# A change to a kernel

A Trainium2 kernel in raw Bass. Each change is traced through the code before it is run; then its result is given, and at the end why.

## The inputs

From the reference program:

~~~python
kernel_name = 'mk_gnn_ffn_d2_gnn_r32_17fb08'
~~~

The reference program's inputs, by name, type and shape:

~~~text
x: float32 [3125, 256]
src: int32 [50000]
dst: int32 [50000]
edge_type_64: int32 [50000]
L0_gnn_W: float32 [256, 256]
L0_gnn_a_src: float32 [8, 32]
L0_gnn_a_dst: float32 [8, 32]
L0_gnn_bias: float32 [256]
L0_ffn_Wr: float32 [256, 8]
L0_ffn_br: float32 [8]
L0_ffn_W1: float32 [8, 256, 512]
L0_ffn_b1: float32 [8, 512]
L0_ffn_W2: float32 [8, 512, 256]
L0_ffn_b2: float32 [8, 256]
L0_ffn_gamma: float32 [256]
L0_ffn_beta: float32 [256]
L1_gnn_query_emb: float32 [256]
L1_gnn_Wq: float32 [256, 256]
L1_gnn_bq: float32 [256]
L1_gnn_Wk: float32 [256, 256]
L1_gnn_bk: float32 [256]
L1_gnn_Wv: float32 [256, 256]
L1_gnn_bv: float32 [256]
L1_gnn_rel_w: float32 [64, 64]
L1_gnn_Wo: float32 [256, 256]
L1_gnn_bo: float32 [256]
L1_gnn_gamma: float32 [256]
L1_gnn_beta: float32 [256]
L1_ffn_router_w: float32 [32, 256]
L1_ffn_router_b: float32 [32]
L1_ffn_W1: float32 [32, 256, 64]
L1_ffn_b1: float32 [32, 64]
L1_ffn_W2: float32 [32, 64, 256]
L1_ffn_b2: float32 [32, 256]
~~~

## The kernel

This version passes the check below. Parts that the changes do not touch are left out, as marked.

~~~python
from contextlib import ExitStack
import numpy as np
import concourse.bass as bass
from concourse import mybir
F32 = mybir.dt.float32
BF16 = mybir.dt.bfloat16
I32 = mybir.dt.int32
U32 = mybir.dt.uint32
ALU = mybir.AluOpType
ACT = mybir.ActivationFunctionType
AX_X = mybir.AxisListType.X
P = 128
# ... lines 13 to 23 left out
BATCH = 16
STEPS = -(-(TILES + WIN - 1) // (2 * BATCH)) * 2 * BATCH
# ... lines 26 to 39 left out
class Chain:
    def __init__(self, eng, sem, count=0):
        self.eng, self.sem, self.count, self.at = eng, sem, count, None
    def enter(self, i, per, trips, first=0):
        self.entered, self.per, self.trips = self.count, per, trips
        self.at = None if isinstance(i, int) else self.count + (i * per if not first else i * per - first * per)
    def leave(self):
        assert self.count - self.entered == self.per, (self.sem, self.count - self.entered, self.per)
        if self.at is not None:
            self.count, self.at = self.entered + self.per * self.trips, None
    def value(self):
        return self.count if self.at is None else self.at + (self.count - self.entered)
# ... lines 52 to 75 left out
def allocate(ctx, nc, k):
    def dram(name, shape, dt):
        return nc.dram_tensor(name, shape, dt).ap()
    def sb(name, shape, dt=F32):
        return ctx.enter_context(nc.sbuf_tensor(name, shape, dt))
    k.dve_steps = ctx.enter_context(nc.semaphore("dve_steps"))
# ... lines 82 to 85 left out
    k.edge_rows = dram("edge_rows", [TROWS, 3 * P], I32)
# ... lines 87 to 91 left out
    k.step_win = dram("step_win", [1, STEPS], I32)
# ... lines 93 to 105 left out
    k.src_col = sb("src_col", [P, STEPS], I32)
    k.win_row = sb("win_row", [1, STEPS + BATCH], I32)
# ... lines 108 to 114 left out
def steps_of_edges(nc, k, a):
    with ExitStack() as ctx:
        def sb(name, shape, dt=F32):
            return ctx.enter_context(nc.sbuf_tensor(name, shape, dt))
        def sem(name):
            return ctx.enter_context(nc.semaphore(name))
        tiles = sb("tiles", [TP, TC, 3, P], I32)
        ends_i = sb("ends_i", [TP, 2, TC], I32)
# ... lines 123 to 133 left out
        tile_i = sb("tile_i", [SP, SC], I32)
        win_f = sb("win_f", [SP, SC])
        win_i = sb("win_i", [SP, SC], I32)
        win_x = sb("win_x", [SP, SC])
        rows = sb("rows", [SP, SC, 3, P], I32)
# ... lines 139 to 164 left out
        def _(pool):
# ... lines 166 to 213 left out
            for c4 in range(SC):
                pool.indirect_dma_start(out=rows[:, c4, :, :].rearrange("p a e -> p (a e)"), out_offset=None,
                                        in_=k.edge_rows[:, :],
                                        in_offset=bass.IndirectOffsetOnAxis(ap=tile_i[:, c4:c4 + 1], axis=0)
                                        ).then_inc(gathered, 16)
        @block.vector
        def _(v):
# ... lines 221 to 274 left out
            c.inc(v.tensor_copy(k.src_col[:, :], ps_b[:, 0:STEPS]))
# ... lines 276 to 306 left out
        def _(sp):
            for j, name in enumerate(("dst", "src", "edge_type_64")):
# ... lines 309 to 314 left out
            for j, name in enumerate(("dst", "src", "edge_type_64")):
# ... lines 316 to 357 left out
        self.before, self.turns = k.ln_rounds + turn + 1, turns
# ... lines 359 to 380 left out
def project_first(nc, k, a):
    with ExitStack() as ctx:
        def sb(name, shape, dt=F32):
            return ctx.enter_context(nc.sbuf_tensor(name, shape, dt))
        def ps(name, shape):
            return ctx.enter_context(nc.psum_tensor(name, shape, F32))
        def sem(name):
            return ctx.enter_context(nc.semaphore(name))
# ... lines 389 to 426 left out
        def _(sp):
# ... lines 428 to 433 left out
            def trip(i):
                for n, (lo, hi) in enumerate(LOTS):
                    wait(sp, h_ready, i * UNR + hi)
                    sp.dma_start(k.h_rows[bass.ds((i * UNR + lo) * P, (hi - lo) * P), :]
# ... lines 438 to 442 left out
        def _(v):
# ... lines 444 to 451 left out
            def trip(i):
                c.enter(i, Norm.LINKS, WROUNDS - 1, first=1)
# ... lines 454 to 479 left out
                act.copy(h[:, j, :], ps_h[j % 2][:, :]).then_inc(h_copied, 1)
                wait(act, h_copied, i * UNR + (j + 1))
                act.copy(ad[:, i * UNR + j, :], h[:, j, R0:RW]).then_inc(h_ready, 1)
            h_copied = sem("h0_copied")
            def trip(i):
                norm.on_scalar(act, i, k.eps)
                turn(i, 0)
                for j in range(1, UNR):
                    turn(i, j)
                    take(i, j - 1)
                take(i, UNR - 1)
            rounds(act, WROUNDS, trip)
        @block.tensor
        def _(pe):
            pe.wait_ge(loaded, all_loaded)
            for c in range(DC):
                for dc in range(DC):
                    mm = pe.transpose(ps_w[:, dc, c * P:(c + 1) * P], w[:, c, dc * P:(dc + 1) * P], k.ident[:, :])
            mm.then_inc(wt, 1)
            pe.wait_ge(abl, 4)
            for dc in range(DC):
                for c in range(DC):
                    mm = pe.matmul(ps_a[:, dc, :], w[:, c, dc * P:(dc + 1) * P],
                                   ablk[:, c, :, :].rearrange("p j h -> p (j h)"),
                                   start=(c == 0), stop=(c == DC - 1))
            mm.then_inc(wt, 1)
            pe.wait_ge(wxr, 2)
            def turn(i, j):
                wait(pe, normed, i * UNR + (j + 1))
                if j >= 2:
                    wait(pe, xt_ready, i * UNR + (j - 1))
                else:
                    wait(pe, xt_ready, i * UNR)
                for c in range(DC):
                    mm = pe.transpose(ps_t[j % 2][:, c, :], xn[:, j, c * P:(c + 1) * P], k.ident[:, :])
                mm.then_inc(turned, 1)
            def multiply(i, j):
                wait(pe, xt_ready, i * UNR + (j + 1))
                wait(pe, h_ready, i * UNR + max(j - 1, 0))
                for c in range(DC):
                    mm = pe.matmul(ps_h[j % 2][:, :], xt[:, j, c, :], wx[:, c, :], start=(c == 0), stop=(c == DC - 1))
                mm.then_inc(mm_done, 1)
            def trip(i):
                turn(i, 0)
                for j in range(1, UNR):
                    turn(i, j)
                    multiply(i, j - 1)
                multiply(i, UNR - 1)
            rounds(pe, WROUNDS, trip)
class Layer:
    def __init__(self, H, F, R, ring, messages, sums, values):
        self.H, self.F, self.R = H, F, R
        self.ring = ring
        self.messages, self.sums, self.values = messages, sums, values
        self.value_column = self.R // (2 * D) * D
        self.PH = BATCH * H
FIRST = Layer(H0, F0, R0, 3, (0, R0), (D, R0), (0, D))
SECOND = Layer(H1, F1, R1, 2, (D - H1, R1), (0, H1), (H1, H1 + D))
GROUP = 4
GROUPS = BATCH // GROUP
BATCHES = STEPS // BATCH
QP = 2
PAIRS = BATCH // QP
def edges(nc, k, L, ctx, accs):
    H, F, PH = L.H, L.F, L.PH
    first = L is FIRST
    mlo, mhi = L.messages
    MW = mhi - mlo
    hsel, hselT, mask, cuts = ((k.hsel8, k.hselT8, k.mask8, k.step_cut8) if first
                               else (k.hsel4, k.hselT4, k.mask4, k.step_cut4))
    rows_of = k.h_rows if first else k.kv_rows
    n = "e0_" if first else "e1_"
    def sb(name, shape, dt=F32):
        return ctx.enter_context(nc.sbuf_tensor(n + name, shape, dt))
    def ps(name, shape):
        return ctx.enter_context(nc.psum_tensor(n + name, shape, F32))
    def sem(name):
        return ctx.enter_context(nc.semaphore(n + name))
    R = L.ring
    two = range(2)
# ... lines 560 to 566 stand in the diff
    HOTS = 4 if first else 2
    of_dst = [sb(f"of_dst{b}", [P, GROUP, P]) for b in range(HOTS)]
    sc = sb("scores", [P, BATCH, H])
    sc2 = sb("scores2", [P, P // H, H])
    fwd = sb("fwd", [PH, P])
    bwd = sb("bwd", [PH, P])
    diff = sb("diff", [PH, P])
    prob = sb("prob", [P, P])
    tip = sb("tip", [P, 2, BATCH])
    run = [sb(f"run{b}", [H, BATCH + 1]) for b in ring]
    join_back = sb("join_back", [H, BATCH])
    back = sb("back", [H, BATCH + 1])
    ctxt = sb("ctxt", [H, 2, BATCH])
    new_max = sb("new_max", [H, 1])
    fall = sb("fall", [H, 1])
    factor = sb("factor", [H, 1])
    diag = sb("diag", [H, H])
    node0 = sb("node0", [H, P])
# ... lines 585 to 594 stand in the diff
    ps_tip = ps_t[0:H, A:A + 2 * BATCH]
    ps_ctx = ps_t[0:PH, A + 2 * BATCH:A + 4 * BATCH]
    ps_fac = ps_t[:, A + 4 * BATCH:A + 4 * BATCH + H]
    if first:
        look = ps("look", [P, BANK])[:, 0:3 * PH].rearrange("p (s j h) -> p s j h", j=3, h=H)
    else:
        typ = [sb(f"typ{b}", [F1, BATCH * P], BF16) for b in ring]
        to_typ = sb("to_typ", [F1, BATCH * P], BF16)
        prod = [sb(f"prod{b}", [P, QP, H * F]) for b in two]
        ps_q = [ps(f"query{b}", [P, QP, D]) for b in two]
        ps_r = [ps(f"relation{b}", [P, BANK])[:, 0:QP * F].rearrange("p (s f) -> p s f", f=F) for b in two]
# ... lines 606 to 612 stand in the diff
    if not first:
        rel_copied = sem("rel_copied")
        rel_added = sem("rel_added")
        BY_POOL = (1, 3, 5, 7)
        rel_sb = sb("relations", [P, QP, F])
    look_used = sem("look_used")
    scored = sem("scored")
    sc_turned = sem("sc_turned")
    tips = sem("tips")
    tips_by_head = sem("tips_by_head")
    fall_ready = sem("fall_ready")
    factor_ready = sem("factor_ready")
    ctx_ready = sem("ctx_ready")
    ctx_back = sem("ctx_back")
    diff_ready = sem("diff_ready")
    prob_ready = sem("prob_ready")
    prob_turned = sem("prob_turned")
    prob_in_rows = sem("prob_in_rows")
    msg_ready = sem("msg_ready")
    hot_ready = sem("hot_ready")
    BY_ACT = range(2, GROUPS) if first else range(GROUPS)
    summed = sem("summed")
    added = sem("added")
    AHEAD = R * BATCH
    ROWS_IN = 16 * BATCH // PARTS
    KR = 16 if first else 32
    block = ctx.enter_context(nc.Block())
    plo = D if first else D - H
    def windows(eng, name):
        sets = []
        def load(m):
            regs = [eng.alloc_register(f"{n}{name}{len(sets)}_{s}") for s in range(BATCH)]
            sets.append(regs)
            eng.load(regs, k.win_row[0:1, bass.ds(m * BATCH, BATCH)])
            return [eng.snap(r, donate=True, min_val=0, max_val=WIN - 1) for r in regs]
        return load
    def after(i, b, d):
        return i + (b + d) // R, (b + d) % R
    def periods(eng, body, first_of, last, chain=None, per=0):
        assert first_of % R == 0
        trips = (last + 1 - first_of) // R
        with eng.Fori(0, trips) as i:
            if chain:
                chain.enter(i, per * R, trips)
            for b in ring:
                body(i + first_of // R if first_of else i, b)
            if chain:
                chain.leave()
        for m in range(first_of + trips * R, last + 1):
            body(m // R, m % R)
    @block.sync
    def _(sp):
        def load_rel(m, b):
            sp.dma_start(rel[b][:, :], k.step_rel[bass.ds(m * BATCH, BATCH), :].rearrange("s e -> (s e)")
                         .partition_broadcast(P)).then_inc(rel_in[b], 16)
            if not first:
                sp.dma_start(typ[b][:, :], k.step_typ[bass.ds(m * BATCH, BATCH), :].rearrange("s e -> (s e)")
                             .partition_broadcast(F1)).then_inc(rel_in[b], 16)
        def load_cut(m, b):
            sp.dma_start(cut[b][:, :], cuts[bass.ds(m * BATCH, BATCH), :, :].rearrange("s h e -> (s h) e")
                         ).then_inc(cut_in[b], 16)
        def refill(i, b):
            m = i * R + b
            sp.wait_ge(diff_ready, m - R + 1)
            load_rel(m, b)
            load_cut(m, b)
        for b in ring:
            load_rel(b, b)
            load_cut(b, b)
        periods(sp, refill, R, BATCHES - 1)
        sp.wait_ge(diff_ready, BATCHES - R + 1)
        load_rel(BATCHES, BATCHES % R)
    @block.gpsimd
# ... lines 686 to 692 stand in the diff
        pool.memset(ctxt[:, :, :], NEG).then_inc(summed, AHEAD)
# ... lines 694 to 708 stand in the diff
            for q in chosen:
                at = slice(q * QP, (q + 1) * QP)
                pool.wait_ge(rows_in[b][q * PARTS // PAIRS], (i + 1) * ROWS_IN)
                pool.wait_ge(rel_copied, (i * R + (b - 1)) * len(BY_POOL) + (BY_POOL.index(q) + 1))
                pool.tensor_tensor(keys[:, at, :, :], keys[:, at, :, :],
                                   rel_sb[:, :, :].unsqueeze(2).to_broadcast([P, QP, H, F]), ALU.add
                                   ).then_inc(rel_added, 1)
        def refill(i, b):
            if not first:
                add_relations(*after(i, b, 1), BY_POOL[:-1])
            for q in range(GROUPS):
                pool.wait_ge(summed, (i * R + b) * BATCH + ((q + 1) * GROUP + AHEAD))
                gather(i + 1, b, q)
                if q == 0 and not first:
                    add_relations(*after(i, b, 1), BY_POOL[-1:])
# ... lines 724 to 730 stand in the diff
    def _(v):
        c = k.chain_on(v)
        def masks(i, b):
            v.wait_ge(rel_in[b], (i + 1) * KR)
            if not first:
                v.tensor_scalar(to_typ[:, :], typ[b][:, :], k.iota_col[0:F1, 0:1], None, ALU.is_equal)
            v.tensor_scalar(to_dst[b][:, :], rel[b][:, :], k.iota_col[:, 0:1], None, ALU.is_equal
                            ).then_inc(masks_ready, 1)
        def scores_first(i, b):
            v.wait_ge(looked, i * R + (b + 1))
            v.wait_ge(rows_in[b][0], (i + 1) * ROWS_IN)
            c.link(v.tensor_reduce(sc[:, :, :], look.rearrange("p s j h -> p s h j"), AX_X, ALU.add))
            c.link(v.tensor_tensor(sc[:, :, :], sc[:, :, :], g[b][:, :, D:D + H], ALU.add))
            v.scalar_tensor_tensor(out=sc2[:, 0:BATCH, :], in0=sc[:, :, :], scalar=0.2, in1=sc[:, :, :],
                                   op0=ALU.mult, op1=ALU.max).then_inc(scored, 1)
        def scores_second(i, b, q, m=None, w=None, adds=()):
            pooled = m is not None and q in BY_POOL
            at = slice(q * QP, (q + 1) * QP)
            keys = g[b][:, at, 0:D].rearrange("p s (h f) -> p s h f", h=H)
            v.wait_ge(looked, (i * R + b) * PAIRS + (q + 1))
            v.wait_ge(rows_in[b][q * PARTS // PAIRS], (i + 1) * ROWS_IN)
            if pooled:
                add(m, adds[:1], w)
                v.wait_ge(rel_added, m * len(BY_POOL) + (BY_POOL.index(q) + 1))
            else:
                c.inc(v.tensor_tensor(keys, keys, ps_r[q % 2].unsqueeze(2).to_broadcast([P, QP, H, F]), ALU.add))
                add(m, adds[:1], w)
                c.wait()
            v.tensor_tensor(prod[q % 2][:, :, :], g[b][:, at, 0:D], ps_q[q % 2][:, :, :], ALU.mult
                            ).then_inc(look_used, 1)
            add(m, adds[1:], w)
            v.wait_ge(look_used, (i * R + b) * PAIRS + (q + 3))
            v.tensor_reduce(sc2[:, at, :], prod[q % 2][:, :, :].rearrange("p s (h f) -> p s h f", h=H), AX_X, ALU.add
                            ).then_inc(scored, 1)
        def scans(b, ini_f, ini_b):
            c.inc(v.tensor_tensor_scan(fwd[:, :], cut[b][:, 0:P], ps_t[0:PH, 0:P], ini_f, ALU.add, ALU.max))
            c.link(v.tensor_tensor_scan(bwd[:, ::-1], cut[b][:, P:0:-1], ps_t[0:PH, P - 1::-1], ini_b,
                                        ALU.add, ALU.max))
        def step_maxima(i, b):
            m = i * R + b
            v.wait_ge(sc_turned, m + 1)
            v.wait_ge(cut_in[b], (i + 1) * 16)
            c.inc(v.tensor_copy(join_back[:, :], k.joined[0:H, 2, bass.ds(m * BATCH, BATCH)]))
            scans(b, NEG, NEG)
            v.tensor_scalar(tip[0:PH, 0, :], mask[:, :], fwd[:, P - 1:P], None, ALU.mult)
            v.tensor_scalar(tip[0:PH, 1, :], mask[:, :], bwd[:, 0:1], None, ALU.mult).then_inc(tips, 1)
        def across_steps(i, b):
            m = i * R + b
            before = run[(b - 1) % R]
            v.wait_ge(tips_by_head, m + 1)
            c.inc(v.tensor_copy(run[b][:, 0:1], before[:, BATCH:BATCH + 1]))
            c.inc(v.tensor_tensor_scan(run[b][:, 1:BATCH + 1], k.joined[0:H, 1, bass.ds(m * BATCH, BATCH)],
                                       ps_tip[:, 0:BATCH], before[:, BATCH:BATCH + 1], ALU.add, ALU.max))
            c.link(v.tensor_tensor_scan(back[:, BATCH - 1::-1], join_back[:, BATCH - 1::-1],
                                        ps_tip[:, 2 * BATCH - 1:BATCH - 1:-1], NEG, ALU.add, ALU.max))
            c.inc(v.tensor_tensor(ctxt[:, 0, :], run[b][:, 0:BATCH], k.joined[0:H, 0, bass.ds(m * BATCH, BATCH)],
                                  ALU.add))
            c.link(v.tensor_tensor(ctxt[:, 1, :], back[:, 1:BATCH + 1],
                                   k.joined[0:H, 0, bass.ds(m * BATCH + 1, BATCH)], ALU.add))
            c.link(v.tensor_tensor(new_max[:, :], back[:, 0:1], ctxt[:, 0, 0:1], ALU.max))
            v.tensor_scalar(fall[:, :], ctxt[:, 0, 0:1], new_max[:, 0:1], -80.0, ALU.subtract, ALU.max
                            ).then_inc(fall_ready, 1)
            v.tensor_scalar(node0[:, :], k.iota_row[0:H, :], rel[b][0:H, 0:1], None, ALU.is_equal)
        def factors(i, b):
            v.wait_ge(factor_ready, i * R + (b + 1))
            v.scalar_tensor_tensor(out=diag[:, :], in0=k.ident[0:H, 0:H], scalar=factor[:, 0:1],
                                   in1=k.ident[0:H, 0:H], op0=ALU.mult, op1=ALU.subtract).then_inc(ctx_ready, 1)
        def differences(i, b, m=0, w=None, adds=()):
            v.wait_ge(ctx_back, i * R + (b + 1))
            c.inc(v.tensor_tensor(ini2[:, :, :], ps_ctx.rearrange("p (j s) -> p j s", j=2),
                                  mask[:, :].unsqueeze(1).to_broadcast([PH, 2, BATCH]), ALU.mult))
            add(m, adds[0:1], w)
            c.wait()
            c.inc(v.tensor_copy(fac[:, :], ps_fac))
            c.inc(v.tensor_reduce(ini[:, :], ini2[:, :, :], AX_X, ALU.add))
            add(m, adds[1:2], w)
            c.wait()
            scans(b, ini[:, 0:1], ini[:, 1:2])
            add(m, adds[2:3], w)
            c.link(v.tensor_tensor(fwd[:, :], fwd[:, :], bwd[:, :], ALU.max))
            v.tensor_tensor(diff[:, :], ps_t[0:PH, 0:P], fwd[:, :], ALU.subtract).then_inc(diff_ready, 1)
        def rescale(m, w):
            v.wait_ge(added, m * BATCH + NB)
            for acc in accs:
                sums = acc[:, w[0], L.sums[0]:L.sums[1]]
                vals = acc[:, w[0], L.values[0]:L.values[1]].rearrange("p (h f) -> p h f", h=H)
                c.inc(v.scalar_tensor_tensor(out=sums, in0=fac[:, :], scalar=1.0, in1=sums,
                                             op0=ALU.add, op1=ALU.mult))
                c.inc(v.scalar_tensor_tensor(out=vals, in0=fac[:, :].unsqueeze(2).to_broadcast([P, H, F]), scalar=1.0,
                                             in1=vals, op0=ALU.add, op1=ALU.mult))
            c.wait()
        def hot(i, b, q):
            ins = v.tensor_tensor(of_dst[q % HOTS][:, :, :], k.iota_row[:, :].unsqueeze(1).to_broadcast([P, GROUP, P]),
                                  k.rel_col[:, bass.ds((i * R + b) * BATCH + q * GROUP, GROUP)].unsqueeze(2)
                                  .to_broadcast([P, GROUP, P]), ALU.is_equal)
            if q in BY_ACT:
                ins.then_inc(hot_ready, 1)
        def values(i, b, q, half):
            if q == half == 0:
                v.wait_ge(prob_in_rows, i * R + (b + 1))
            lo = q * GROUP + half * GROUP // 2
            steps = slice(lo, lo + GROUP // 2)
            vals = g[b][:, steps, 0:D].rearrange("p s (h f) -> p s h f", h=H)
            pr = g[b][:, steps, plo:plo + H]
            ins = v.tensor_tensor(vals, vals, pr.unsqueeze(3).to_broadcast([P, GROUP // 2, H, F]), ALU.mult)
            if half:
                ins.then_inc(hot_ready, 1)
        def make(i, b, q):
            hot(i, b, q)
            if q not in BY_ACT:
                values(i, b, q, 0)
                values(i, b, q, 1)
        def add(m, steps, w):
            for s in steps:
                v.wait_ge(summed, m * BATCH + (s + 1 + AHEAD))
                v.wait_ge(added, m * BATCH + (s + NB + 1 - len(accs)))
                acc = accs[s % len(accs)]
                v.tensor_tensor(acc[:, w[s], :], acc[:, w[s], :], psm[s % NB], ALU.add).then_inc(added, 1)
        load_windows = windows(v, "dve_w")
        def period(i, b):
            m = i * R + b
            i1, b1 = after(i, b, 1)
            if first:
                scores_first(i1, b1)
                hot(i, b, 0)
                w = load_windows(m)
                rescale(m, w)
                values(i, b, 0, 0)
                values(i, b, 0, 1)
                step_maxima(i1, b1)
                make(i, b, 1)
                across_steps(i1, b1)
                add(m, [0], w)
                hot(i, b, 2)
                add(m, [1], w)
                factors(i1, b1)
                add(m, [2], w)
                hot(i, b, 3)
                add(m, [3], w)
                masks(*after(i, b, 2))
                add(m, range(4, 8), w)
                differences(i1, b1, m, w, [8, 9, 10])
                add(m, range(11, BATCH), w)
            else:
                hot(i, b, 0)
                hot(i, b, 1)
                w = load_windows(m)
                rescale(m, w)
                for q in range(PAIRS):
                    if q == 5:
                        hot(i, b, 2)
                    scores_second(i1, b1, q, m, w, range(2 * q - 6, 2 * q - 4) if q >= 3 else ())
                hot(i, b, 3)
                step_maxima(i1, b1)
                add(m, [10], w)
                across_steps(i1, b1)
                add(m, [11, 12], w)
                factors(i1, b1)
# ... lines 889 to 894 stand in the diff
        for acc in accs:
            c.link(v.memset(acc[:, :, :], 0.0))
        if first:
            scores_first(0, 0)
        else:
            for q in range(PAIRS):
                scores_second(0, 0, q)
        step_maxima(0, 0)
        across_steps(0, 0)
        factors(0, 0)
        differences(0, 0)
        masks(*after(0, 0, 1))
        periods(v, period, 0, BATCHES - 2, c, 15 + 2 * len(accs) + (2 if first else PAIRS - len(BY_POOL)))
        m, i, b = BATCHES - 1, (BATCHES - 1) // R, (BATCHES - 1) % R
        w = load_windows(m)
        rescale(m, w)
        for q in range(GROUPS):
            make(i, b, q)
            if q or not first:
                lo = (q - first) * GROUP
                add(m, range(lo, lo + GROUP), w)
        if first:
            add(m, range(BATCH - GROUP, BATCH), w)
    @block.scalar
    def _(act):
        def values(i, b, q):
            for s in range(q * GROUP, (q + 1) * GROUP):
                for h in range(H):
                    lo = L.value_column + h * F
                    x = g[b][:, s, lo:lo + F]
                    ins = act.activation(x, x, ACT.Copy, scale=g[b][:, s, plo + h:plo + h + 1])
            ins.then_inc(msg_ready, 1)
        def fall_factor(m):
            act.wait_ge(fall_ready, m + 1)
            act.activation(factor[:, :], fall[:, :], ACT.Exp).then_inc(factor_ready, 1)
        def probabilities(m, b):
            act.wait_ge(diff_ready, m + 1)
            act.activation(prob[0:PH, :], diff[:, :], ACT.Exp).then_inc(prob_ready, 1)
            act.wait_ge(prob_turned, m + 1)
            act.copy(g[b][:, :, plo:plo + H],
                     ps_t[:, P:P + PH].rearrange("p (s h) -> p s h", h=H)).then_inc(prob_in_rows, 1)
        def period(i, b):
            m1, b1 = i * R + (b + 1), (b + 1) % R
            act.wait_ge(prob_in_rows, m1)
            if first:
                values(i, b, 2)
                fall_factor(m1)
                values(i, b, 3)
            else:
                for q in BY_ACT:
                    pair = BY_POOL[q]
                    act.wait_ge(looked, m1 * PAIRS + (pair + 1))
                    act.copy(rel_sb[:, :, :], ps_r[pair % 2]).then_inc(rel_copied, 1)
                    values(i, b, q)
                fall_factor(m1)
            probabilities(m1, b1)
        fall_factor(0)
        probabilities(0, 0)
        periods(act, period, 0, BATCHES - 2)
        act.wait_ge(prob_in_rows, BATCHES)
        for q in BY_ACT:
            values(0, (BATCHES - 1) % R, q)
    @block.tensor
    def _(pe):
        load_windows = windows(pe, "pe_w")
        def look_first(m, b, scores):
            w = load_windows(m)
            pe.wait_ge(masks_ready, m + 1)
            if scores:
                pe.wait_ge(scored, m)
            for s in range(BATCH):
                mm = pe.matmul(look[:, s, :, :].rearrange("p j h -> p (j h)"), to_dst[b][:, s * P:(s + 1) * P],
                               k.by_dst[:, w[s], :, :].rearrange("p j h -> p (j h)"), start=True, stop=True)
            mm.then_inc(looked, 1)
        def look_second(m, b, q, w):
            pe.wait_ge(look_used, m * PAIRS + (q + 1))
            for t in range(QP):
                s = q * QP + t
                for j in range(3):
                    pe.matmul(ps_q[q % 2][:, t, :], to_dst[b][:, s * P:(s + 1) * P],
# ... lines 975 to 984 left out
        def turn_scores(m):
            pe.wait_ge(scored, m + 1 if first else (m + 1) * PAIRS)
# ... lines 987 to 1001 left out
        def sums(m, b, steps):
            for s in steps:
                q = s // GROUP
                if s % GROUP == 0:
                    pe.wait_ge(hot_ready, m * GROUPS + (q + 1))
                    if q in BY_ACT:
                        pe.wait_ge(msg_ready, m * len(BY_ACT) + (q - BY_ACT[0] + 1))
                pe.wait_ge(added, m * BATCH + (s + 1))
                pe.matmul(psm[s % NB], of_dst[q % HOTS][:, s % GROUP, :], g[b][:, s, mlo:mhi],
                          start=True, stop=True).then_inc(summed, 1)
        def period(i, b):
            m = i * R + b
            m1, b1 = m + 1, (b + 1) % R
            if first:
# ... lines 1016 to 1039 left out
        if first:
# ... lines 1041 to 1049 left out
        if first:
# ... lines 1051 to 1055 left out
        periods(pe, period, 0, BATCHES - 2)
        pe.wait_ge(prob_in_rows, BATCHES)
        sums(BATCHES - 1, (BATCHES - 1) % R, range(BATCH))
def mix_first(nc, k, a):
    with ExitStack() as ctx:
        def sb(name, shape, dt=F32):
            return ctx.enter_context(nc.sbuf_tensor(name, shape, dt))
        def sem(name):
            return ctx.enter_context(nc.semaphore(name))
# ... lines 1065 to 1079 left out
        def _(pool):
            for r in range(WROUNDS):
                at = slice(r * UNR, (r + 1) * UNR)
                if r:
                    pool.wait_ge(merged, r)
                pool.tensor_tensor(k.acc0[:, at, :], k.acc0[:, at, :], k.acc0_odd[:, at, :], ALU.add
                                   ).then_inc(merged, 1)
        @block.vector
        def _(v):
            c = k.chain_on(v)
            v.wait_ge(loaded, all_loaded)
            def trip(i):
                c.enter(i, Norm.LINKS + 6, WROUNDS - 1, first=1)
                at = bass.ds(i * UNR, UNR)
                vals = k.acc0[:, at, 0:D].rearrange("p w (h f) -> p w h f", h=H0)
                wait(v, merged, i + 1)
                c.link(v.tensor_scalar(inv[:, :, :], k.acc0[:, at, D:R0], 1e-10, None, ALU.max))
                c.inc(v.tensor_tensor(k.x[:, at, :], k.x[:, at, :],
# ... lines 1098 to 1100 left out
                c.link(v.tensor_tensor(k.x[:, at, :], k.x[:, at, :], k.acc0[:, at, 0:D], ALU.add))
                norm.on_vector(v, c, i, lambda j: k.x[:, i * UNR + j, :])
                v.tensor_copy(k.rstd[:, at], norm.rstd[:, :])
                c.inc(v.tensor_copy(k.mean[:, at], norm.mv[:, :, 0]))
# ... lines 1105 to 1112 left out
        def _(act):
            def trip(i):
                norm.on_scalar(act, i, k.eps)
                for j in range(UNR):
                    wait(act, turned, i * UNR + (j + 1))
                    act.copy(k.xt[:, :, bass.ds((i * UNR + j) * P, P)],
# ... lines 1119 to 1135 left out
def route_first(nc, k, a):
    with ExitStack() as ctx:
        def sb(name, shape, dt=F32):
            return ctx.enter_context(nc.sbuf_tensor(name, shape, dt))
        def sem(name):
            return ctx.enter_context(nc.semaphore(name))
# ... lines 1142 to 1148 left out
        idx = sb("idx", [1, 8], I32)
# ... lines 1150 to 1222 left out
        def _(sp):
# ... lines 1224 to 1226 left out
            for e in range(TOP):
                x = sp.value_load(idx[0:1, e:e + 1], min_val=0, max_val=E0 - 1)
                one_of = bass.ds(x, 1)
# ... lines 1230 to 1239 left out
def feed_first(nc, k, a):
    with ExitStack() as ctx:
        def sb(name, shape, dt=F32):
            return ctx.enter_context(nc.sbuf_tensor(name, shape, dt))
        def sem(name):
            return ctx.enter_context(nc.semaphore(name))
# ... lines 1246 to 1282 left out
        def _(pe):
            def trip(i):
                for t in range(UP):
# ... lines 1286 to 1288 left out
                    for dc in range(DC):
                        mm = pe.matmul(ps_h[t % 4][:, 0:HALF], k.w1[:, e, dc, f * P:(f + 1) * P],
                                       k.xt[:, dc, bass.ds(i * RN + half * HALF, HALF)],
# ... lines 1292 to 1313 left out
        def _(v):
            c = k.chain_on(v)
            v.wait_ge(loaded, all_loaded)
            def trip(i):
                c.enter(i, UNR + 1 + 1 + Norm.LINKS + UNR + 3, WROUNDS - 1, first=1)
                for j in range(UNR):
                    w = i * UNR + j
                    c.inc(v.tensor_scalar(z[:, j, :], k.x[:, w, :], k.mean[:, bass.ds(w, 1)],
                                          k.rstd[:, bass.ds(w, 1)], ALU.subtract, ALU.mult))
# ... lines 1323 to 1338 left out
                at = bass.ds(i * UNR, UNR)
                c.link(v.tensor_tensor(k.x[:, at, :], k.x[:, at, :], z[:, :, :], ALU.add))
# ... lines 1341 to 1343 left out
    def sb(name, shape, dt=F32):
        return ctx.enter_context(nc.sbuf_tensor(name, shape, dt))
# ... lines 1346 to 1353 left out
def project_second(nc, k, a):
    with ExitStack() as ctx:
        def sb(name, shape, dt=F32):
            return ctx.enter_context(nc.sbuf_tensor(name, shape, dt))
        def sem(name):
            return ctx.enter_context(nc.semaphore(name))
# ... lines 1360 to 1384 left out
        def _(sp):
            def trip(i):
                for ready, dst, of, kept in ((normed, k.xin1_rows, xn, xn_kept), (kv_ready, k.kv_rows, kv, kv_kept)):
                    for n, (lo, hi) in enumerate(LOTS):
                        wait(sp, ready, i * UNR + hi)
                        sp.dma_start(dst[bass.ds((i * UNR + lo) * P, (hi - lo) * P), :]
# ... lines 1391 to 1396 left out
        def _(v):
# ... lines 1398 to 1414 left out
            def trip(i, last=0):
                c.enter(i, 0 if last else Norm.LINKS, WROUNDS - 2, first=1)
# ... lines 1417 to 1495 left out
def mix_second(nc, k, a):
    with ExitStack() as ctx:
        def sb(name, shape, dt=F32):
            return ctx.enter_context(nc.sbuf_tensor(name, shape, dt))
        def sem(name):
            return ctx.enter_context(nc.semaphore(name))
# ... lines 1502 to 1544 left out
        def _(sp):
# ... lines 1546 to 1556 left out
            load_val(slice(0, RN))
            load_xin(slice(0, RN))
            def trip(i):
                rows = bass.ds((i + 1) * RN, RN)
# ... lines 1561 to 1568 left out
        def _(v):
# ... lines 1570 to 1575 left out
            def attend(r):
                at = slice(r * UNR, (r + 1) * UNR)
                acc = k.acc1[:, at, H1:H1 + D].rearrange("p w (h f) -> p w h f", h=H1)
                c.link(v.tensor_scalar(nz[:, at, :], k.acc1[:, at, 0:H1], 0.0, None, ALU.is_equal))
                c.link(v.tensor_tensor(inv[:, :, :], nz[:, at, :], k.acc1[:, at, 0:H1], ALU.add))
                c.link(v.reciprocal(inv[:, :, :], inv[:, :, :]))
                c.link(v.tensor_tensor(acc, acc, inv[:, :, :].unsqueeze(3).to_broadcast(four), ALU.mult))
            def message(i):
                at = bass.ds(i * UNR, UNR)
                vals = val[:, :, :].rearrange("p w (h f) -> p w h f", h=H1)
                wait(v, val_in, (i + 1) * 16)
                c.link(v.tensor_tensor(vals, vals, nz[:, at, :].unsqueeze(3).to_broadcast(four), ALU.mult))
                c.inc(v.tensor_tensor(val[:, :, :], val[:, :, :], k.acc1[:, at, H1:H1 + D], ALU.add))
# ... lines 1589 to 1594 left out
            def trip(i, last=False):
                c.enter(i, 2 * Norm.LINKS + 3 + UNR + (0 if last else 2), WROUNDS - 2, first=1)
                at = bass.ds(i * UNR, UNR)
# ... lines 1598 to 1610 left out
                c.link(v.tensor_tensor(k.x[:, at, :], k.x[:, at, :], z[:, :, :], ALU.add))
                c.link(v.tensor_tensor(k.x[:, at, :], k.x[:, at, :],
# ... lines 1613 to 1657 left out
        def _(pool):
# ... lines 1659 to 1665 left out
            def trip(i, last=False):
# ... lines 1667 to 1669 left out
                pool.tensor_copy(k.xn5[:, bass.ds(i * UNR, UNR), :], y[:, :, :]).then_inc(xn_kept, 1)
# ... lines 1671 to 1674 left out
        def _(pe):
# ... lines 1676 to 1680 left out
            def turn(bank, src):
                for c in range(DC):
                    mm = pe.transpose(bank[:, c * P:(c + 1) * P], src[:, c * P:(c + 1) * P], k.ident[:, :])
# ... lines 1684 to 1719 left out
def place(nc, k, a):
    with ExitStack() as ctx:
        def sb(name, shape, dt=F32):
            return ctx.enter_context(nc.sbuf_tensor("place_" + name, shape, dt))
        def sem(name):
            return ctx.enter_context(nc.semaphore(name))
        before = sb("before", [P, P])
# ... lines 1727 to 1733 left out
        tiles_i = sb("tiles_i", [P, E1], I32)
# ... lines 1735 to 1750 left out
        def _(pool):
# ... lines 1752 to 1759 left out
            for w in range(WIN):
                pool.indirect_dma_start(out=k.sorted_rows[:, :],
                                        out_offset=bass.IndirectOffsetOnAxis(ap=k.slot_of[:, w:w + 1], axis=0),
                                        in_=k.xn5[:, w, :], in_offset=None).then_inc(scattered, 16)
# ... lines 1764 to 1823 left out
def feed_second(nc, k, a, out):
    with ExitStack() as ctx:
        def sb(name, shape, dt=F32):
            return ctx.enter_context(nc.sbuf_tensor(name, shape, dt))
        def sem(name):
            return ctx.enter_context(nc.semaphore(name))
# ... lines 1830 to 1859 left out
        def experts(eng, name):
            sets = []
            def load(i):
                regs = [eng.alloc_register(f"{name}{len(sets)}_{t}") for t in tiles]
                sets.append(regs)
                eng.load(regs, k.expert_of[0:1, bass.ds(i * FR, FR)])
# ... lines 1866 to 1868 left out
        def _(pool):
# ... lines 1870 to 1876 left out
            for w in range(WIN):
                pool.indirect_dma_start(out=back[:, w, :], out_offset=None, in_=k.y_rows[:, :],
                                        in_offset=bass.IndirectOffsetOnAxis(ap=k.slot_of[:, w:w + 1], axis=0)
                                        ).then_inc(back_in[w // LOT], 16)
        @block.sync
        def _(sp):
            def load(i, t):
                wait(sp, turned, (i - 1) * FR + (t + 1))
                sp.dma_start(rows[t][:, :], k.sorted_rows[bass.ds((i * FR + t) * P, P), :]).then_inc(rows_in[t], 16)
            def store(i, t):
                wait(sp, y_ready, i * FR + (t + 1))
                sp.dma_start(k.y_rows[bass.ds((i * FR + t) * P, P), :], y[t][:, :]).then_inc(y_kept[t], 16)
# ... lines 1889 to 1908 left out
        def _(v):
# ... lines 1910 to 1925 left out
            for r in range(WROUNDS):
                at = slice(r * UNR, (r + 1) * UNR)
                v.wait_ge(back_in[at.start // LOT], 16 * (min(WIN, (at.start // LOT + 1) * LOT) - at.start // LOT * LOT))
                v.scalar_tensor_tensor(out=k.x[:, at, :], in0=back[:, at, :], scalar=0.0, in1=k.x[:, at, :],
# ... lines 1930 to 1986 left out
def build(nc, a, out):
    k = Kernel()
    with ExitStack() as ctx:
        def sb(on, name, shape, dt=F32):
            return on.enter_context(nc.sbuf_tensor(name, shape, dt))
# ... lines 1992 to 2012 left out
        with ExitStack() as stage:
# ... lines 2014 to 2021 left out
            k.slot_of = sb(stage, "slot_of", [P, WIN], I32)
            k.expert_of = sb(stage, "expert_of", [1, SLOTS], I32)
# ... lines 2024 to 2030 left out
_INS = ['x', 'src', 'dst', 'edge_type_64', 'L0_gnn_W', 'L0_gnn_a_src', 'L0_gnn_a_dst', 'L0_gnn_bias',
# ... lines 2032 to 2050 left out
~~~

## The check

Each version is built for the chip and then run in the instruction-level simulator with its race detector on. The run must end, and the outputs must be finite and agree with the reference within bounds. A version can fail by a data race, a semaphore race, a deadlock, NaN or inf, wrong values, a read of memory that it has not written, or a refusal by the build. The simulator fills memory that was never written with NaN and refuses most reads of bytes that still belong to an earlier tile.

## Change 1, to the kernel above

~~~diff
--- before.py
+++ after.py
@@ -560,7 +560,6 @@
     ring = range(R)
     PARTS = 1 if first else 2
     g = [sb(f"rows{b}", [P, BATCH, L.R]) for b in ring]
-    src_i = [sb(f"src{b}", [P, BATCH], I32) for b in ring]
     rel = [sb(f"rel{b}", [P, BATCH * P], BF16) for b in ring]
     cut = [sb(f"cut{b}", [PH, P + 4]) for b in ring]
     to_dst = [sb(f"to_dst{b}", [P, BATCH * P], BF16) for b in ring]
@@ -585,10 +584,8 @@
     ini2 = sb("ini2", [PH, 2, BATCH])
     ini = sb("ini", [PH, 2])
     fac = sb("fac", [P, H])
-    tock = sb("tock", [P, 1])
-    tick = sb("tick", [P, 1])
     NB = 6 if first else 3
-    ZEROED = 3 if first else 6
+    ZEROED = 2 if first else 5
     psm = [ps(f"sum{b}", [P, BANK])[:, 0:MW] for b in range(NB)]
     ps_t = ps("turned", [P, BANK])
     A = 2 * P
@@ -606,7 +603,6 @@
     zeroed = sem("zeroed")
     rel_in = [sem(f"rel_in{b}") for b in ring]
     cut_in = [sem(f"cut_in{b}") for b in ring]
-    src_ready = sem("src_ready")
     rows_in = [[sem(f"rows_in{b}_{part}") for part in range(PARTS)] for b in ring]
     masks_ready = sem("masks_ready")
     looked = sem("looked")
@@ -686,7 +682,6 @@
     def _(pool):
         pool.memset(run[R - 1][:, :], NEG).then_inc(zeroed, 1)
         pool.memset(back[:, :], NEG).then_inc(zeroed, 1)
-        pool.memset(tock[:, :], 0.0).then_inc(zeroed, 1)
         for t in () if first else (sc2, prob, tip):
             pool.memset(t[:], 0.0).then_inc(zeroed, 1)
         pool.wait_ge(zeroed, ZEROED)
@@ -694,15 +689,10 @@
         pool.memset(ini[:, :], NEG).then_inc(look_used, 2)
         pool.memset(fac[:, :], 0.0).then_inc(added, NB)
         def gather(i, b, q):
-            m = i * R + b
-            steps = slice(q * GROUP, (q + 1) * GROUP)
-            pool.tensor_copy(src_i[b][:, steps], k.src_col[:, bass.ds(m * BATCH + steps.start, GROUP)]
-                             ).then_inc(src_ready, 1)
-            pool.wait_ge(src_ready, (m * GROUPS + q) * 2 + 1)
-            pool.tensor_tensor(tick[:, :], tock[:, :], tock[:, :], ALU.add).then_inc(src_ready, 1)
-            for s in range(steps.start, steps.stop):
+            at = (i * R + b) * BATCH
+            for s in range(q * GROUP, (q + 1) * GROUP):
                 pool.indirect_dma_start(out=g[b][:, s, :], out_offset=None, in_=rows_of[:, :],
-                                        in_offset=bass.IndirectOffsetOnAxis(ap=src_i[b][:, s:s + 1], axis=0)
+                                        in_offset=bass.IndirectOffsetOnAxis(ap=k.src_col[:, at + s:at + s + 1], axis=0)
                                         ).then_inc(rows_in[b][q * PARTS // GROUPS], 16)
         def add_relations(i, b, chosen):
             keys = g[b][:, :, 0:D].rearrange("p s (h f) -> p s h f", h=H)
@@ -724,7 +714,8 @@
         for b in ring:
             for q in range(GROUPS):
                 gather(0, b, q)
-        periods(pool, refill, 0, BATCHES - R - 1)
+        for m in range(BATCHES - R):
+            refill(m // R, m % R)
         if not first:
             add_relations((BATCHES - 1) // R, (BATCHES - 1) % R, BY_POOL)
     @block.vector
@@ -889,6 +880,7 @@
                 masks(*after(i, b, 2))
                 differences(i1, b1, m, w, [13, 14, 15])
         v.wait_ge(zeroed, ZEROED)
+        v.wait_ge(added, NB)
         v.wait_ge(summed, AHEAD)
         v.wait_ge(look_used, 2)
         masks(0, 0)
~~~

### Trace

**Step 1. The diff, hunk by hunk.**
- Hunk 1 removes `src_i[b]`, R int32 buffers of [P, 16].
- Hunk 2 removes `tock` and `tick`, and `ZEROED` goes from 3/6 to 2/5.
- Hunk 3 removes the semaphore `src_ready`.
- Hunk 4 removes the memset of `tock`.
- Hunk 5 rewrites `gather`: no copy, no wait, no tick. The DMA takes its offsets from `k.src_col[:, at + s:at + s + 1]`.
- Hunk 6 replaces `periods(pool, refill, ...)` by a Python loop over `m`.
- Hunk 7 adds `v.wait_ge(added, NB)` to the vector prologue.

**Step 2. Do the remaining memsets reach ZEROED?** In the first layer `run[R - 1]` and `back` each add 1 to `zeroed`, and the loop over `()` adds none: 2. In the second layer `sc2`, `prob` and `tip` add three: 5. Both `pool.wait_ge(zeroed, ZEROED)` and `v.wait_ge(zeroed, ZEROED)` ask for exactly the total, so all memsets have finished and no wait is starved.

**Step 3. Names removed.** The printed uses of `src_i`, `tick`, `tock` and `src_ready` all lie in removed lines. Lines 975-1055 of the tensor block are partly left out. What is printed of them concerns PE waits and matmuls, and no printed PE line names these.

**Step 4. Is the new offset operand in bounds and written?** `k.src_col` is [P, STEPS] I32, and `v.tensor_copy(k.src_col[:, :], ps_b[:, 0:STEPS])` writes every column. First gather: i=0, b=0, q=0 gives columns 0 to 3. For q=3 they are 12 to 15. First layer, R=3: initial gathers cover batches 0 to 2, columns 0 to 47. Then refill m=0 calls `gather(1, 0, q)`, so `at` = 3·16 = 48. Refill m=4 gives i=1, b=1 and `gather(2, 1, q)`, batch 7, `at` = 112. The last refill, m = BATCHES−4, fills batch BATCHES−1, whose last column is BATCHES·16−1 = STEPS−1. With R=2 the first refill fills batch 2 and the last again fills BATCHES−1. Each batch is gathered once, with no column out of range.

**Step 5. Is the operand legal?** It is a [P, 1] int32 column with a row pitch of STEPS elements. The same kind of column of a wider table appears as `k.slot_of[:, w:w + 1]`. Because `refill` is now called with Python integers, `at + s` is a plain integer, so no register enters the offset slice. The Trainium skill's page on DMA puts indirect transfers on GpSimd, and the issuing engine is still `pool`.

**Step 6. Who orders the write of `src_col` before the DMA's read?** The writer is the vector engine in `steps_of_edges`, an earlier block. The old gather already read those bytes on Pool in its first `pool.tensor_copy`, without a wait inside this block. The order therefore came from between the stages, which applies equally to the offset read on the same queue. No later write of `k.src_col` is printed, so no write-after-read hazard appears either. The old copy had two: a write to `src_i` before the DMA, and its reuse R batches on. Both vanish with the buffer. The code at the boundary between the blocks is left out.

**Step 7. What else did the removed wait order?** `pool.wait_ge(src_ready, ...)` stood after the three memsets `ctxt`, `ini`, `fac`, so a completed row gather once implied that those were done. Now rows may land while a memset is still in flight. Consumers are taken one by one.
- `ctxt`: its memset raises `summed` by AHEAD, and vector has `v.wait_ge(summed, AHEAD)`.
- `ini`: its memset raises `look_used` by 2, and vector has `v.wait_ge(look_used, 2)`.
- `fac`: its memset raises `added` by NB. Vector writes it in `differences(0, 0)`, before any `rescale` wait. The new `v.wait_ge(added, NB)` stands ahead of that, so this hole is shut.
- `run`, `back`, `prob`, `tip`, `sc2`: covered by `zeroed`. `prob` is written by ACT only after `diff_ready`, which vector raises after its `zeroed` wait.

**Step 8. Can the added wait race or stall?** Before vector's first `add`, the only increment of `added` is the memset's NB (6 or 3). Vector's own increments follow in program order in the period loop. The threshold is met by exactly one source. Pool reaches the memset after `zeroed` alone, needing nothing from vector. No cycle.

**Step 9. Refill over live rows.** Refill m=0 in layer one waits, for q=0, `summed` ≥ 0·16 + 4 + 48 = 52: steps 0 to 3 of batch 0 have been multiplied. Then `g[0][:, 0:4]` is overwritten. For q=3 the value is 64. Refill m=4 asks 64 + 4 + 48 = 116. PE's matmul raises `summed` itself, after `hot_ready` and, for ACT groups, `msg_ready`, so the value writers of those rows are behind it. These waits are the old ones with integers in place of the loop register.

**Step 10. Pool's relation adds in layer two.** Refill m=0 calls `after(0, 0, 1)` = (0, 1): `rel_copied` ≥ (0 + 0)·4 + 1 for q=1, up to 3 for q=5. Then gather q=0, then the add for q=7 with 4. Refill m=1 gives `after(0, 1, 1)` = (1, 0): (2 − 1)·4 + 1 = 5, correct. The last refill is m = BATCHES−3, serving batch BATCHES−2, and the final call serves BATCHES−1.

Does dropping the tick let a gather pass a pending Pool add on the same rows? The add at m works on `g[b1]`, the gather on `g[b]` with b1 ≠ b. Batch m's own adds were consumed through `v.wait_ge(rel_added, ...)` before its scores, hence before its `summed`. Ordered. The same chain protects `rows_in[b]`: its next increments come only after every wait on the previous fill has passed.

**Step 11. Queue pressure and loop form.** The initial burst is R·16 indirect DMAs, 48 or 32, as before, since the old wait never awaited a DMA. Unrolling raises Pool's instruction count to about one DMA per step and layer. The engines' loops are separate, and the loop on `pool` passed no chain, so no count is disturbed. SBUF use shrinks.

**Step 12. Weighing.** No fault was found. The riskiest new access is the DMA's direct offset read of `k.src_col`, closed by its full write in `steps_of_edges` and the integer `at`. The subtlest lost order, on `fac`, is closed by `v.wait_ge(added, NB)`. What remains uncertain is the left-out block boundary and the longer unrolled stream. The forecast is a pass.

Verdict before the run: it passes the check (chance of passing: 85 in 100).

### Result

The version passed the check. It also gave the right result on a Trainium2 chip.

## Why change 1 passed

A near version failed with a data race:

~~~text
RaceCondition: Single-core race (core 0)
WRITE(e0_fac) without proper synchronization with prior op WRITE(e0_fac) which is Pool instruction #45, but this WRITE is only synchronized with Pool instructions through #44.
Prior Instruction I-834 :  PL Memset out=[dt.float32@e0_fac_set:[[8, 128], [1, 8]]] mode=Const constant=0  update:S[e0_added]+=6
Current Instruction I-1337 : DVE TensorCopy wait:S[dve_steps]>=126 out=[dt.float32@e0_fac_set:[[8, 128], [1, 8]]] in=[dt.float32@e0_turned_set+320:[[512, 128], [1, 8]]]  update:S[dve_steps]++1
~~~

From that version to this one (the hunks that bear on the fault; 6 others are left out):

~~~diff
--- before.py
+++ after.py
@@ -888,4 +881,5 @@
                 differences(i1, b1, m, w, [13, 14, 15])
         v.wait_ge(zeroed, ZEROED)
+        v.wait_ge(added, NB)
         v.wait_ge(summed, AHEAD)
         v.wait_ge(look_used, 2)
~~~

The weak spot is `fac`. Pool clears it with `pool.memset(fac[:, :], 0.0).then_inc(added, NB)`, and vector first overwrites it in `differences(0, 0)` with `v.tensor_copy(fac[:, :], ps_fac)`. The start kernel ordered the two indirectly. Each gather waited on `src_ready`, raised by Pool compute instructions issued after the memset, and vector waited on the rows those gathers brought.

Removing the copy and tick breaks that chain: an indirect DMA queued behind the memset does not await its completion. The version keeps the order with the new `v.wait_ge(added, NB)`. Before vector's first `add`, only that memset raises `added`, so reaching 6 or 3 proves it done. `ctxt` and `ini` keep their own waits, on `summed` and `look_used`.

The near version lacked that line; its other differences are not printed. The message names exactly this pair: Pool Memset I-834, with `S[e0_added]+=6`, and DVE TensorCopy I-1337, both on `e0_fac`. The DVE write was synchronized through Pool #44 only, one instruction short of #45.

The rule, from the message and the code: a write by another engine must await the earlier write's completion. The Trainium skill's overview likewise says engines synchronize only through semaphores.

The trace in hindsight. The forecast was right. Step 7 decided it: it names the order lost with `src_ready`, takes the three memsets singly and finds `fac` closed only by the new wait. Step 8 shows that wait has one source.

Step 2 overstates: "all memsets have finished". `zeroed` counts two memsets (five in the second layer); those of `ctxt`, `ini` and `fac` come later and raise `summed`, `look_used` and `added`. Step 7 covers them. Step 6 miscounts where it gives the old copy two write-after-read hazards: the write of `src_i` before the DMA was a read-after-write, and only the reuse R batches on was a write-after-read. Both still vanish with the buffer.

The counts 48, 112, 52, 116 and 5 recount correctly. Step 6 rested on the left-out boundary between blocks, and Step 3 partly on left-out PE lines. The passes settle the unseen order of `src_col` and the unrolled Pool stream for this build and the tested run.

To carry over. When a Pool compute instruction and its semaphore wait are removed ahead of a DMA, list every earlier Pool memset whose completion that wait implied, and check that each one's next user on another engine still awaits that memset's completion, directly or through another engine's wait, as ACT does for `prob` through `diff_ready`.
